# A change to a kernel

A Trainium2 kernel in raw Bass. Each change is traced through the code before it is run; then its result is given, and at the end why.

## The inputs

From the reference program:

~~~python
kernel_name = 'mk_seq_postln_d1_jaxref_r4_a7640d'
_drawn_inputs = setup_inputs
def setup_inputs(seed: int=0):
    np.random.seed(seed)
    _w = jnp.asarray
    def _L0_attn_setup():
        import jax, jax.numpy as jnp
        import numpy as np
        B, S, D, H = (2, 512, 512, 16)
        HD = D // H
        key = jax.random.key(seed)
        kx, kq, kk, kv, ko = jax.random.split(key, 5)
        scale = 1.0 / np.sqrt(D)
        return {'x': jax.random.normal(kx, (B, S, D), dtype=jnp.float32), 'wq': jax.random.normal(kq, (D, D), dtype=jnp.float32) * scale, 'wk': jax.random.normal(kk, (D, D), dtype=jnp.float32) * scale, 'wv': jax.random.normal(kv, (D, D), dtype=jnp.float32) * scale, 'wo': jax.random.normal(ko, (D, D), dtype=jnp.float32) * scale}
    _L0_attn_in = _L0_attn_setup()
    def _L0_ffn_setup():
        import jax, jax.numpy as jnp
        import numpy as np
        RANK = 64
        SCALING = 1.0 / RANK
        TEMPERATURE = 1.0
        key = jax.random.key(seed)
        k_x, k_a, k_b, k_w = jax.random.split(key, 4)
        B_, S, D = (4, 512, 512)
        E, R, O = (8, RANK, 512)
        x = jax.random.normal(k_x, (B_, S, D), dtype=jnp.float32)
        A = jax.random.normal(k_a, (E, R, D), dtype=jnp.float32) * (1.0 / np.sqrt(D))
        Bw = jax.random.normal(k_b, (E, O, R), dtype=jnp.float32) * 0.02
        Wr = jax.random.normal(k_w, (E, D), dtype=jnp.float32) * (1.0 / np.sqrt(D))
        br = jnp.zeros((E,), dtype=jnp.float32)
        return {'x': x, 'A': A, 'B': Bw, 'Wr': Wr, 'br': br}
    _L0_ffn_in = _L0_ffn_setup()
    _d = {'L0_attn_x': _L0_attn_in['x'], 'L0_attn_wq': _L0_attn_in['wq'], 'L0_attn_wk': _L0_attn_in['wk'], 'L0_attn_wv': _L0_attn_in['wv'], 'L0_attn_wo': _L0_attn_in['wo'], 'L0_ffn_A': _L0_ffn_in['A'], 'L0_ffn_B': _L0_ffn_in['B'], 'L0_ffn_Wr': _L0_ffn_in['Wr'], 'L0_ffn_br': _L0_ffn_in['br']}
    _x0 = _d['L0_attn_x']
    _d['L0_attn_x'] = jax.random.normal(jax.random.fold_in(jax.random.key(seed), 1), (4, 1024, 512), dtype=_x0.dtype)
    del _x0
    return _d
def setup_inputs(seed=0):
    import zlib
    import numpy as np
    out = dict(_drawn_inputs(seed))
    spreads = {'L0_ffn_br': (0.0, 0.8)}
    factors = {'L0_ffn_A': 8.0, 'L0_ffn_B': 8.0, 'L0_ffn_Wr': 8.0}
    for name, (base, spread) in spreads.items():
        noise = np.random.default_rng([zlib.crc32(name.encode()), seed]).standard_normal(out[name].shape)
        drawn = base * np.exp(spread * noise) if base else spread * noise
        out[name] = jnp.asarray(drawn.astype(out[name].dtype))
    for name, factor in factors.items():
        out[name] = (out[name] * factor).astype(out[name].dtype)
    return out
~~~

## The kernel

This version passes the check below. Parts that the changes do not touch are left out, as marked.

~~~python
from contextlib import ExitStack
import concourse.bass as bass
from concourse import mybir
def build_attention_lora_moe_block(nc, xT, x, wqT, wkT, wvT, woT, aT, bT, wrT, br, out):
    f32, f32r = mybir.dt.float32, mybir.dt.float32r
    ALU, ACT, AX = mybir.AluOpType, mybir.ActivationFunctionType, mybir.AxisListType
    D, TOK = xT.shape
    B, S, _ = x.shape
    E = br.shape[1]
    R = aT.shape[1] // E
    HD = 32
    H = D // HD
    KT = D // 128
    KB = S // 128
    PAIRS = H // 2
    QUADS = H // 4
    UNITS = 2 * KB
    HALVES = 2 * UNITS
    SLOTS = B * PAIRS
    LAST = SLOTS - 1
    MAXES = 4 * KB
# ... lines 22 to 25 left out
    MAX_AT = 26
# ... lines 27 to 33 left out
    PASSES = 3
# ... lines 35 to 45 left out
    CHUNKS = {"qk": PASSES * KT, "v": PASSES * KT, "o": KT, "part": KT - 1, "h": PASSES * KT, "z": PASSES * KT, "t1": 1, "t2": 1,
# ... lines 47 to 78 left out
    for batch in range(B):
        at, final = PAIRS * batch, batch + 1 == B
        if batch == 0:
# ... lines 82 to 88 left out
        else:
            whole = 1 if batch == 1 else 4
            outputs = tiles("o", batch - 1, 0, KB)
            first = 0 if batch == 1 else 2
            PLAN[at] = tiles("v", batch, whole, KB - whole) + outputs[:first]
            PLAN[at + 1] = outputs[first:6 + first]
            if final:
                PLAN[at + 1].insert(-1, ("t1", KB * (batch - 1)))
            fill = qks(batch + 1, 0, 14) if not final else []
            for n, pieces in enumerate(spread(outputs[6 + first:] + expert_pieces(batch - 1, fill), [1] * 5)):
                PLAN[at + 2 + n] = pieces
            if not final:
                TO[at + 7], FROM[at + PAIRS] = 24, 6
            PLAN[at + 7] = tiles("part", 0, 0, 4) if final else qks(batch + 1, 14, 2) + tiles("v", batch + 1, 0, 4)
    OPENING = qks(0, 0, 4) + tiles("v", 0, 0, 6) + [("max_t", 0)] + tiles("v", 0, 6, 2)
    EARLY = {("v", n, PASSES * kt + PASSES - 1): 1 + (n > 2) for n in range(1, 6) for kt in range(KT)}
    FIRST_MAXES = [2 * KB * i + 2 * qb for i in range(2) for qb in range(KB // 2)]
    FIRST_MAXES += [m for m in range(MAXES) if m not in FIRST_MAXES]
    AT, ENDS = {}, {}
    ORDER = [piece for piece in OPENING if piece[0] != "max_t"]
    def apart(chunks):
        for chunk in [chunk for chunk in chunks if chunk[0] == "lg"]:
            middle = ("h", chunk[1], PASSES * KT // 2)
            if middle in chunks:
                chunks.remove(chunk)
                chunks.insert(chunks.index(middle), chunk)
        return chunks
    for s in range(SLOTS):
        chunks = apart([(kind, n, c) for kind, n in PLAN[s] for c in range(CHUNKS[kind])])
        begin, end, spent, total = FROM.get(s, 0), TO.get(s, HALVES), 0, sum(cost(kind) for kind, _, _ in chunks)
        for kind, n, c in chunks:
            half = HALVES * s + begin + int((end - begin) * (spent + cost(kind) / 2) / total)
            AT.setdefault(half, []).append((kind, n, c))
            if c + 1 == CHUNKS[kind]:
                ENDS.setdefault(half, []).append((kind, n))
            spent += cost(kind)
        ORDER += [piece for piece in PLAN[s] if piece[0] not in SHORT]
    LOAD_X, X_HIGH, X_PASS, X_LOW, KEEP_X, AGAIN_X = {}, {}, {}, {}, {}, {}
    for batch in range(1, B):
        for turn in range(2):
            c = turn if batch == 1 else 1 - turn
            if batch == 1:
                load, first, step = HALVES * 3 + (1, 9)[c], HALVES * 3 + 10 + 9 * c, 2
            elif turn == 0:
                load, first, step = HALVES * (PAIRS * (batch - 1) + 1) + 3, HALVES * (PAIRS * (batch - 1) + 1) + 11, 4
            else:
                load = 1 + max(half for half, done in ENDS.items() if ("qk", 16 * batch + 7) in done)
                first, step = load + 6, 3
# ... lines 137 to 143 stand in the diff
                    KEEP_X[place + 8] = batch, kt
        if batch > 1:
            for t in range(KB // 2):
                AGAIN_X[HALVES * PAIRS * batch + (-3, 2, 5, 8)[t]] = batch, t
    SPLIT_AT, WR_AT = {"a": HALVES * 4, "b": HALVES * 5 + 28}, HALVES * 2 + 20
    ITEMS, made = {}, MAXES
    for half in range(HALVES * SLOTS):
        s, h = divmod(half, HALVES)
        if s < 2:
            late = 5 * s
            until = MAXES * (s + 1) + min(MAXES, max(0, MAXES * (h + 1 - late) // (MAX_AT - 3 * (s == 0) - late)))
            if s and h >= MAX_AT:
                until += 2 * (h + 1 - MAX_AT)
        else:
            until = half + 1 + MAXES + 2 * LEAD
        ITEMS[half] = range(made, max(made, min(until, MAXES * SLOTS)))
        made = ITEMS[half].stop
    def second(s):
        return s % 2 == 1 and (s < PAIRS - 1 or s > PAIRS * (B - 1))
    def tail(s):
        return s < PAIRS or s % PAIRS == PAIRS - 1
    def adds(s):
# ... lines 166 to 172 stand in the diff
    BEGIN = {}
    for half, chunks in AT.items():
        for kind, n, c in chunks:
            if c == 0:
                BEGIN[kind, n] = half
    FIXED = [HALVES * s + MAX_AT for s in range(LAST)] + [HALVES * s + den_at(s) for s in range(1, SLOTS)]
    def move(piece, low, high):
        others = FIXED + [half for other, half in PLACE.items() if other[0] in ("t1", "t2", "lg") and other != piece]
        old = PLACE[piece]
        new = min(range(low, high + 1), default=old,
                  key=lambda half: (10 * sum(max(0, APART - abs(half - other)) for other in others) + abs(half - old), half))
        if new != old:
            AT[old].remove((*piece, 0))
            ENDS[old].remove(piece)
            AT.setdefault(new, []).append((*piece, 0))
            ENDS.setdefault(new, []).insert(0, piece)
            PLACE[piece] = new
    for n in range(KB * (B - 1)):
        move(("t1", n), PLACE["t1", n], min(PLACE["t1", n] + 4, BEGIN["h", n] - 4))
        move(("lg", n), PLACE["t1", n] + 4, PLACE["h", n] - 2)
        move(("t2", n), PLACE["t2", n], min(PLACE["t2", n] + 3, BEGIN["z", n] - 4))
    TURNS, TURN, FREES, frees = [], {}, {}, 0
    def next_turn(what):
        TURN[what], FREES[what] = len(TURNS), frees + (what[0] not in SHORT)
        TURNS.append(what)
        return FREES[what]
    for g in range(MAXES):
        frees = next_turn(("max", g))
# ... lines 201 to 210 stand in the diff
            batch, turn, kt = X_PASS[half]
            frees = next_turn(("xi", 2 * KT * batch + KT * turn + kt))
# ... lines 213 to 218 stand in the diff
    CLOSING += [("t1", FIRST + 1), ("o", FIRST + 7), ("lg", FIRST + 1)]
    for t in range(KB - 1):
        CLOSING.append(("t2", FIRST + t))
        CLOSING.append(("h", FIRST + t + 1))
        if t + 2 < KB:
            CLOSING.append(("t1", FIRST + t + 2))
            CLOSING.append(("z", FIRST + t))
            CLOSING.append(("lg", FIRST + t + 2))
    FINAL_T2, FINAL_Z = ("t2", FIRST + KB - 1), ("z", FIRST + KB - 2)
    CLOSING += [FINAL_T2, FINAL_Z, ("z", FIRST + KB - 1)]
    NORM, NORMS = {}, []
    for batch in range(B):
        for kind in ("o", "z"):
            for t in range(0, KB, 2):
                alone = (batch, kind, t) == (B - 1, "z", KB - 2)
                for group in ([(t, 1), (t + 1, 1)] if alone else [(t, 2)]):
                    NORMS.append(group)
                    for m in range(group[1]):
                        NORM[kind, KB * batch + group[0] + m] = len(NORMS) - 1
    def ends(half, kind):
        return [n for k, n in ENDS.get(half, ()) if k == kind]
    ctx = ExitStack()
    with ctx:
        def sb(name, shape, dt=f32):
            return ctx.enter_context(nc.sbuf_tensor(name, shape, dt))
        def twins(name, shape):
            with nc.sbuf_tensor(name + "_f", shape, f32) as plain:
                pass
            return plain, sb(name, shape, f32r)
        def ps(name):
            return ctx.enter_context(nc.psum_tensor(name, [128, 512], f32))
        def sem(name):
            return ctx.enter_context(nc.semaphore(name))
        qk_d = nc.dram_tensor("qk_parts", (B, 4, D, S), f32).ap()
        wqk_d = nc.dram_tensor("wqk_parts", (SLICES, 128, 2, KT * 128), f32).ap()
        wv_d, a_d, b_d = (nc.dram_tensor(n, (128, 2, KT, D), f32).ap() for n in ("wv_parts", "a_parts", "b_parts"))
        x_d = nc.dram_tensor("x_parts", (B - 2, 128, 2, KT, 512), f32).ap()
        den_d = nc.dram_tensor("den_parts", (SLOTS, 4, 512), f32).ap()
        wqk_f, wqk_s = twins("wqk_s", [128, 2, 2, KT, 128])
        (wide_f, wide), (wb_f, wb), wo_s = twins("wide", [128, 2, KT, D]), twins("wb", [128, 2, KT, D]), sb("wo_s", [128, KT, D])
        (wr_f, wr_s), br_s = twins("wr_s", [128, KT, 2, E]), sb("br_s", [128, E])
        xT_f, xT_s = twins("xT_s", [128, 2, KT, 512])
        split = sb("split", [128, 2, 512], f32r)
        stack0, stack1 = sb("stack0", [128, 3, 2, S], f32r), sb("stack1", [128, 2, 2, S], f32r)
# ... lines 263 to 281 left out
        x_hi, xi_ready, x_lo = sem("x_hi"), sem("xi_ready"), sem("x_lo")
        raw_loaded, slice_hi, slice_lo, slices_stored = [sem(f"raw_loaded{i}") for i in range(3)], sem("slice_hi"), sem("slice_lo"), sem("slices_stored")
# ... lines 284 to 296 left out
        mx_ready, mx_done, comb_done = sem("mx_ready"), sem("mx_done"), sem("comb_done")
# ... lines 298 to 301 left out
        norm_done = sem("norm_done")
# ... lines 303 to 309 left out
        FREED_BY = {"qk": lo_done, "v": v_done, "o": o_added, "part": part_added, "h": hm_done, "z": z_added, "t1": yT_done,
                    "t2": hmT_done, "lg": eq_done, "xi": x_lo}
# ... lines 312 to 314 left out
        for turn, piece in enumerate(TURNS):
            BANK[piece] = mx[turn % NMX]
# ... lines 317 to 327 left out
        def sums(s):
            if not second(s):
                return Psum[:, :, :]
            if s < PAIRS:
                return wo_s[:, :, :].rearrange("p (i a) d -> p i (a d)", i=2)
            return wqk_f[:, :, :, :, :].rearrange("p i a k n -> p i (a k n)")
        def raw_slice(j, place):
            g, kind = j // 2, j % 2
            return place[:, KT * kind:KT * kind + KT, 128 * g:128 * g + 128]
# ... lines 337 to 344 left out
        def x_half(b, c):
            return (wb_f, wb) if b < 2 and c else (xT_f, xT_s)
        def res(b):
            return x_tail if b + 1 == B else r[:, :, :]
        def den_half(s):
            return HALVES * (s + 1) + den_at(s + 1)
        def norm_half(s):
            return HALVES * (s + 2) + 4 if s and s % PAIRS == 0 else den_half(s) + 13
        def summed(v):
            p, k = divmod(v, UNITS)
            if p == LAST:
# ... lines 356 to 360 left out
        def _(sp):
# ... lines 362 to 378 left out
            def load_wo():
                sp.wait_ge(den_done, PAIRS - 2)
# ... lines 381 to 387 left out
            def load_parts(q, i, at, signal):
                b, h = q // PAIRS, 2 * (q % PAIRS) + i
# ... lines 390 to 398 left out
            def load_stack(q, i):
                b, g = q // PAIRS, q % PAIRS // 2
# ... lines 401 to 403 left out
                if free >= 0:
                    sp.wait_ge(sc_ready, HALVES * (free + 1))
                load_parts(q, i, slice(0, S), (loaded0[q % 3], loaded1[q % 2])[i])
            def load_max(q):
                sp.wait_ge(mx_done, FREES["max_t", q])
# ... lines 409 to 429 left out
            for m in range(2 * KT):
# ... lines 431 to 433 left out
                sp.dma_start(x_half(0, c)[0][:, 1, kt, :], xT_v[:, kt, 512 * c:512 * c + 512]).then_inc(x_first[m], 16)
# ... lines 435 to 445 left out
            for half in range(HALVES * SLOTS):
                s, h = divmod(half, HALVES)
                b, p = divmod(s, PAIRS)
# ... lines 449 to 467 left out
                if h == 2 and s == PAIRS - 1:
                    load_wo()
                for after, job in ((1, spread_den), (8, store_rec), (9, load_rden)):
                    if s and h == den_at(s) + after:
                        job(s - 1)
                if h == MAX_AT + 1 and s < LAST:
# ... lines 474 to 478 left out
        def _(pool):
# ... lines 480 to 495 left out
            def add(s, k):
                unit, i = UNITS * s + k, k % 2
                so_far = ADDS_BEFORE[s] + (k // 2 - 1 if s == LAST else k - 3)
                pool.wait_ge(exp_done, 2 * unit + 2)
                if k < 4:
                    if k == 2:
                        before = [q for q in range(s) if second(q) == second(s)]
                        if before:
                            pool.wait_ge(den_done, before[-1] + 1)
                        if s == PAIRS * (B - 1) + 1:
# ... lines 506 to 522 left out
            def normalise(s, added, deviations, lows):
                b, p = divmod(s, PAIRS)
# ... lines 525 to 527 left out
                if lows:
                    pool.wait_ge(x_lo, lows)
# ... lines 530 to 543 left out
            def x_low(b, turn, kt):
                pool.wait_ge(x_hi, 2 * KT * b + KT * turn + kt + 1)
                pool.tensor_tensor(xT_s[:, 1, kt, :], xT_f[:, 1, kt, :], xT_s[:, 0, kt, :].bitcast(f32), ALU.subtract).then_inc(x_lo, 1)
            def ab_low(n, kt):
                pool.wait_ge(ab_hi, KT * n + kt + 1)
                pool.tensor_tensor(r_s[:, KT + kt, :], r[:, KT + kt, :], r_s[:, kt, :].bitcast(f32), ALU.subtract).then_inc(ab_lo, 1)
            added = deviations = lows = 0
            for half in range(HALVES * SLOTS):
                s, h = divmod(half, HALVES)
                for kind in ("o", "z"):
                    for n in ends(half - 2, kind):
                        if n % 2:
                            deviation(NORM[kind, n])
                            deviations += 1
                for back in (1, 2):
                    if s >= back and norm_half(s - back) == half:
                        normalise(s - back, added, deviations, lows)
                if h % 2 and 2 <= h // 2 < adds(s) + 2 and (s < LAST or h % 4 == 1):
                    add(s, h // 2)
                    added += 1
                if half in X_LOW and X_LOW[half][0] > 1:
                    x_low(*X_LOW[half])
                    batch, turn, kt = X_LOW[half]
                    lows = 2 * KT * batch + KT * turn + kt + 1
                if half == WR_AT + 1:
                    pool.wait_ge(wr_hi, 1)
                    pool.tensor_tensor(wr_s[:, :, 1, :], wr_f[:, :, 1, :], wr_s[:, :, 0, :].bitcast(f32), ALU.subtract).then_inc(wr_lo, 1)
                for n, place in enumerate(SPLIT_AT.values()):
                    if half in range(place + 4, place + 4 + 4 * KT, 4):
                        ab_low(n, (half - place) // 4 - 1)
            for group in range(NORM["o", FIRST], len(NORMS)):
                deviation(group)
        @block.tensor
        def _(pe):
            def take_turn(what):
                turn = TURN[what]
                if turn >= NMX:
                    old, n = TURNS[turn - NMX]
                    if old in SHORT:
                        pe.wait_ge(FREED_BY[old], n + 1)
                    else:
                        pe.wait_ge(mx_done, FREES[old, n])
                return BANK[what]
            def begin(piece, last):
                if not last and piece[0] in SHORT:
                    return take_turn(piece)
                late = BEFORE["last", piece] if last else BEFORE[piece]
                if late and late[0] == "den":
                    pe.wait_ge(rec_done, LAST + 4)
# ... lines 593 to 609 stand in the diff
                    j = load_of(n)
# ... lines 611 to 617 stand in the diff
                kt, (b, kb) = c // PASSES, divmod(n, KB)
                half, at = kb // 4, slice(128 * (kb % 4), 128 * (kb % 4) + 128)
                x_parts = x_half(b, half)[1]
                if c == 0:
                    if b > 1 and half:
                        pe.wait_ge(x_again[kb % 4], 16 * (b - 1))
                    else:
                        pe.wait_ge(x_lo, 2 * KT * b + KT * (half + 1 if b < 2 else 2))
                    if b > 1:
                        pe.wait_ge(wv_loaded, 16 * (b - 1))
                if n == 0 and c % PASSES == 0:
                    pe.wait_ge(wv_lo, kt + 1)
                done = one_of_three(bank[:, :], [x_parts[:, i, kt, at] for i in range(2)], [wide[:, i, kt, :] for i in range(2)], c)
                if c == PASSES * KT - 1:
                    done.then_inc(v_ready, 1)
            def o(n, kt, bank, only=False):
                t = n % KB
                if kt == 0 and n == 0:
                    pe.wait_ge(wo_loaded, 16)
                if t == 0:
                    pe.wait_ge(norm_done, 2 * PAIRS * (n // KB + 1))
                done = pe.matmul(bank[:, :], attT[:, kt, 128 * t:128 * t + 128], wo_s[:, kt, :],
                                 start=(kt == 0 or only), stop=(kt == KT - 1))
                if kt == KT - 1:
                    done.then_inc(o_ready, 1)
            def part(t, kt, bank):
                if t == 0 and kt == 0:
                    pe.wait_ge(norm_done, 2 * (SLOTS - 2))
                done = pe.matmul(bank[:, :], attT[:, kt, 128 * t:128 * t + 128], wo_s[:, kt, :],
                                 start=(kt == 0), stop=(kt == KT - 2))
                if kt == KT - 2:
                    done.then_inc(part_ready, 1)
            def t1(n, _, bank):
                pe.wait_ge(y_done, n + 1)
                for kt in range(KT):
                    done = pe.transpose(bank[:, 128 * kt:128 * kt + 128], res(n // KB)[:, n % KB, 128 * kt:128 * kt + 128], ident[:, :])
                done.then_inc(t1_ready, 1)
            def lg(n, _, bank):
                pe.wait_ge(yT_done, n + 1)
                if n == 0:
                    pe.wait_ge(wr_lo, 1)
                for kt in range(KT):
                    for i in range(2):
                        columns = (2 - i) * E
                        done = pe.matmul(bank[:, 0:columns], yT[:, i, 128 * kt:128 * kt + 128],
                                         wr_s[:, kt, :, :].rearrange("p a e -> p (a e)")[:, 0:columns],
                                         start=(kt == 0 and i == 0), stop=(kt == KT - 1 and i == 1))
                done.then_inc(lg_ready, 1)
            def h(n, c, bank):
                kt, at = c // PASSES, slice(128 * (c // PASSES), 128 * (c // PASSES) + 128)
# ... lines 668 to 670 left out
                done = one_of_three(bank[:, :], [yT[:, i, at] for i in range(2)], [wide[:, i, kt, :] for i in range(2)], c)
                if c == PASSES * KT - 1:
                    done.then_inc(h_ready, 1)
            def t2(n, _, bank):
                pe.wait_ge(hm_done, n + 1)
                for kt in range(KT):
                    done = pe.transpose(bank[:, 128 * kt:128 * kt + 128], hm[:, 128 * kt:128 * kt + 128], ident[:, :])
                done.then_inc(t2_ready, 1)
            def z(n, c, bank):
                kt, at = c // PASSES, slice(128 * (c // PASSES), 128 * (c // PASSES) + 128)
# ... lines 681 to 683 left out
                done = one_of_three(bank[:, :], [hm_parts(n)[:, i, at] for i in range(2)], [wb[:, i, kt, :] for i in range(2)], c)
                if c == PASSES * KT - 1:
                    done.then_inc(z_ready, 1)
            def den(s, _, bank=None):
                if bank is None:
                    bank = take_turn(("den", s))
                pe.wait_ge(add_done, ADDS_BEFORE[s + 1])
                if s == LAST:
                    pe.wait_ge(last_added, adds(s) // 2)
                for n in range(1 + tail(s)):
                    for c in range(2):
                        for i in range(2):
                            at = HD * (2 * c + i)
                            block = P[:, (UNITS * (s + 1) - 2 + i) % NP, :] if n else sums(s)[:, i, :]
                            done = pe.matmul(bank[at:at + HD, :], ones[:, :], block[:, 512 * c:512 * c + 512],
                                             start=(n == 0), stop=(n == tail(s)))
                done.then_inc(den_done, 1)
            def max_t(q):
                pe.wait_ge(comb_done, q + 1)
                bank = take_turn(("max_t", q))
                pe.transpose(bank[0:2 * KB, 0:128], mm[:, :, :].rearrange("p i a -> p (i a)"), ident[:, :]).then_inc(mt_ready, 1)
            def xi(b, c, kt):
# ... lines 706 to 708 left out
                pe.wait_ge(x_hi, 2 * KT * b + KT * c + kt + 1)
                pe.matmul(bank[:, :], ident_r[:, :], x_half(b, c)[1][:, 0, kt, :], start=True, stop=True).then_inc(xi_ready, 1)
            KIND = {"qk": qk, "v": v, "o": o, "part": part, "t1": t1, "lg": lg, "h": h, "t2": t2, "z": z, "den": den}
            def max_item(g):
                q, m = divmod(g, MAXES)
                if q == 0:
                    m = FIRST_MAXES[m]
                if g == 0:
                    pe.wait_ge(const_ready, CONSTS)
                    pe.wait_ge(ones_rows, 2)
                i, qb, c = m // (2 * KB), m // 2 % KB, m % 2
                if q == 0:
                    pe.wait_ge(first_half[i], 48)
                if (g >= KB if q == 0 else m % (2 * KB) == 0):
                    pe.wait_ge((loaded0[q % 3], loaded1[q % 2])[i], 48 * (q // (3, 2)[i] + 1))
                bank = take_turn(("max", g))
                pe.matmul(bank[:, :], stack(q, i)[0:3 * HD, 1, 128 * qb:128 * qb + 128],
                          stack(q, i)[0:3 * HD, 0, 512 * c:512 * c + 512], start=True, stop=True).then_inc(mx_ready, 1)
            def score(unit, c):
                s, k = divmod(unit, UNITS)
                kb, i = k // 2, k % 2
                if k == 0 and c == 0:
                    pe.wait_ge(m_loaded, 64 * (s + 1))
                if unit:
                    pe.wait_ge(exp_done, 2 * unit + c - 1)
                pe.matmul(sc[c][:, :], stack(s, i)[0:KS, 0, 128 * kb:128 * kb + 128],
                          stack(s, i)[0:KS, 1, 512 * c:512 * c + 512], start=True, stop=True).then_inc(sc_ready, 1)
            def out_block(s, kb):
                pe.wait_ge(exp_done, 2 * (UNITS * s + 2 * kb + 2))
                if s % PAIRS == 0:
                    pe.wait_ge(v_done, KB * (s // PAIRS) + kb + 1)
                if kb == 0 and s:
                    pe.wait_ge(pv_copied, s)
                for c in range(2):
                    for i in range(2):
                        at, head = HD * (2 * c + i), 2 * (s % PAIRS) + i
                        done = pe.matmul(pv[at:at + HD, :], V[:, kb, HD * head:HD * head + HD],
                                         P[:, (UNITS * s + 2 * kb + i) % NP, 512 * c:512 * c + 512],
                                         start=(kb == 0), stop=(kb == KB - 1))
                done.then_inc(pv_done, 1)
            early = iter(range(MAXES))
            for piece in OPENING:
                kind, n = piece
                if kind == "max_t":
                    max_t(n)
                    continue
                bank = begin(piece, False)
                for c in range(CHUNKS[kind]):
                    KIND[kind](n, c, bank)
                    for _ in range(EARLY.get((kind, n, c), 0)):
                        max_item(next(early))
            for half in range(HALVES * SLOTS):
# ... lines 761 to 770 stand in the diff
                    for kb in blocks(s - 1, UNITS + k):
                        if kb < KB:
                            out_block(s - 1, kb)
                if c == 1:
                    for kb in blocks(s, k):
                        out_block(s, kb)
                if half in X_PASS:
                    xi(*X_PASS[half])
# ... lines 779 to 784 stand in the diff
            pe.wait_ge(mx_done, max(FREES.values()))
            for piece in CLOSING:
                kind, n = piece
                if piece == FINAL_T2:
                    ahead = begin(FINAL_Z, True)
                    for c in range(CHUNKS["z"] // 2):
                        z(FINAL_Z[1], c, ahead)
                if piece == FINAL_Z:
                    for c in range(CHUNKS["z"] // 2, CHUNKS["z"]):
                        z(n, c, ahead)
                    continue
                bank = begin(piece, True)
                if kind == "o":
                    o(n, KT - 1, bank, True)
                else:
                    for c in range(CHUNKS[kind]):
                        KIND[kind](n, c, bank)
        @block.scalar
        def _(act):
            for kind, source in enumerate((wqT, wkT)):
                act.dma_start(r[:, KT * kind:KT * kind + KT, 0:128], source.rearrange("(k p) n -> p k n", p=128)[:, :, 0:128]) \
                    .then_inc(raw_loaded[0], 16)
            xT_w = xT.rearrange("(k p) t -> p k t", p=128)
            def load_x(b, c):
                if b > 1 and c == 0:
                    act.wait_ge(x_kept, 16 * KT * (b - 1))
                    act.wait_ge(qk_ready, 16 * b + 8)
                elif b:
                    act.wait_ge(qk_ready, 16 * b)
                    act.wait_ge(v_ready, KB * b)
                act.dma_start(x_half(b, c)[0][:, 1, :, :], xT_w[:, :, S * b + 512 * c:S * b + 512 * c + 512]).then_inc(x_loaded[c], 16)
            def keep_x(b, kt):
                act.wait_ge(x_lo, 2 * KT * b + kt + 1)
                act.dma_start(x_d[b - 2, :, :, kt, :], xT_s[:, :, kt, :].bitcast(f32)).then_inc(x_kept, 16)
            def again_x(b, t):
                act.wait_ge(qk_ready, 16 * (b + 1))
                act.wait_ge(v_ready, KB * b + KB // 2)
                at = slice(128 * t, 128 * t + 128)
                act.dma_start(xT_s[:, :, :, at].bitcast(f32), x_d[b - 2][:, :, :, at]).then_inc(x_again[t], 16)
            def load_raw_ab(n):
                act.wait_ge(slices_stored, 32 * SLICES)
                act.wait_ge(qk_ready, 16)
                if n:
                    act.wait_ge(ab_stored, 16 * KT)
# ... lines 829 to 832 left out
            def load_res(b):
# ... lines 834 to 836 left out
                elif b:
# ... lines 838 to 854 left out
            def x_high(b, turn, kt):
                c = turn if b < 2 else 1 - turn
                plain, rounded = x_half(b, c)
# ... lines 858 to 861 left out
                act.activation(rounded[:, 0, kt, :], plain[:, 1, kt, :], ACT.Copy).then_inc(x_hi, 1)
# ... lines 863 to 865 left out
            def slice_high(j):
                act.wait_ge(raw_loaded[min(j // 2, 2)], 32)
                act.activation(slice_parts(j)[0], raw_slice(j, r), ACT.Copy).then_inc(slice_hi, 1)
# ... lines 869 to 887 left out
            def copy_v(n):
                act.wait_ge(v_ready, n + 1)
                if n >= KB:
                    act.wait_ge(pv_done, KB * (PAIRS * (n // KB) - 1) + n % KB + 1)
# ... lines 892 to 897 left out
            def copy_max(q):
# ... lines 899 to 901 left out
                act.activation(mrow[:, 0, :], BANK["max_t", q][0:2 * KB, 0:128], ACT.Copy).then_inc(mhi_done, 1)
# ... lines 903 to 909 left out
            def copy_hmT(n, bank):
# ... lines 911 to 914 left out
                elif n:
# ... lines 916 to 953 left out
            for half in range(HALVES * SLOTS):
# ... lines 955 to 957 left out
                b, p, h = s // PAIRS, s % PAIRS, half % HALVES
# ... lines 959 to 972 left out
                for n, place in enumerate(SPLIT_AT.values()):
                    if half == place - 8:
                        load_raw_ab(n)
                    if half in range(place + 20, place + 20 + 4 * KT, 4):
                        store_ab(n, (half - place) // 4 - 5)
                if half % HALVES == MAX_AT and s < LAST:
# ... lines 979 to 983 left out
                for kind, n in ENDS.get(half, ()):
                    if kind == "qk":
                        hi_part(n)
                    elif kind == "v":
                        copy_v(n)
                    elif kind == "t1":
                        copy_yT(n, BANK[kind, n])
                    elif kind == "t2":
                        copy_hmT(n, BANK[kind, n])
                if half in X_HIGH:
                    x_high(*X_HIGH[half])
# ... lines 995 to 998 left out
                for n, place in enumerate(SPLIT_AT.values()):
                    if half in range(place, place + 4 * KT, 4):
                        ab_high(n, (half - place) // 4)
# ... lines 1002 to 1006 left out
            copy_out(LAST)
            for kind, n in CLOSING:
# ... lines 1009 to 1014 left out
                elif kind == "lg":
                    softmax_sum(n)
                elif kind == "t2":
# ... lines 1018 to 1024 left out
        def _(dve):
            def max_item(g):
                q, m = divmod(g, MAXES)
                at = m if q else FIRST_MAXES[m]
                dve.wait_ge(mx_ready, g + 1)
                dve.tensor_reduce(mxc[:, q % 2, at:at + 1], BANK["max", g][:, :], AX.X, ALU.max).then_inc(mx_done, 1)
                if m == MAXES - 1:
                    dve.wait_ge(mx_done, FREES["max", g])
                    if q:
                        dve.wait_ge(mt_ready, q)
                    dve.tensor_reduce(mm[:, :, :], mxc[:, q % 2, :].rearrange("p (i a c) -> p i a c", i=2, c=2), AX.X,
                                      ALU.max, negate=True).then_inc(comb_done, 1)
            def max_lo(q):
                dve.wait_ge(mhi_done, q + 1)
                dve.tensor_tensor(mrow[:, 1, :], BANK["max_t", q][0:2 * KB, 0:128], mrow[:, 0, :].bitcast(f32),
                                  ALU.subtract).then_inc(mx_done, 1)
            def x_low(c, kt):
                plain, rounded = x_half(0, c)
                dve.wait_ge(x_hi, KT * c + kt + 1)
                dve.tensor_tensor(rounded[:, 1, kt, :], plain[:, 1, kt, :], rounded[:, 0, kt, :].bitcast(f32), ALU.subtract).then_inc(x_lo, 1)
            def x_low_passed(b, c, kt):
                n, (plain, rounded) = 2 * KT * b + KT * c + kt, x_half(b, c)
                dve.wait_ge(x_loaded[c], 16 * b)
                dve.wait_ge(xi_ready, n - 2 * KT + 1)
                dve.tensor_tensor(rounded[:, 1, kt, :], plain[:, 1, kt, :], BANK["xi", n][:, :], ALU.subtract).then_inc(x_lo, 1)
# ... lines 1050 to 1056 left out
            def slice_low(j):
                high, low = slice_parts(j)
                dve.wait_ge(slice_hi, j + 1)
# ... lines 1060 to 1063 left out
            def copy_den(s):
                dve.wait_ge(den_done, s + 1)
                if s:
                    dve.wait_ge(norm_done, 2 * s)
                dve.tensor_copy(den_s[:, :], BANK["den", s][:, :]).then_inc(mx_done, 1)
# ... lines 1069 to 1077 left out
            def last_add(k):
                unit = UNITS * LAST + k
                before = [q for q in range(LAST) if second(q) == second(LAST)]
                dve.wait_ge(exp_done, 2 * unit + 2)
                if k == 3:
                    dve.wait_ge(den_done, before[-1] + 1)
                    dve.tensor_tensor(sums(LAST)[:, 1, :], P[:, (unit - 2) % NP, :], P[:, unit % NP, :], ALU.add).then_inc(last_added, 1)
                else:
                    dve.wait_ge(last_added, k // 2 - 1)
                    dve.tensor_tensor(sums(LAST)[:, 1, :], sums(LAST)[:, 1, :], P[:, unit % NP, :], ALU.add).then_inc(last_added, 1)
            def last_normalise(c, bank):
                p = PAIRS - 1
                if c == 0:
                    dve.wait_ge(den_done, SLOTS)
                    dve.wait_ge(norm_done, 2 * LAST)
                    for n in range(4):
                        dve.reciprocal(den_s[:, 128 * n:128 * n + 128], bank[:, 128 * n:128 * n + 128]).then_inc(rec_done, 1)
                    dve.wait_ge(rec_done, LAST + 4)
                    dve.wait_ge(pv_copied, SLOTS)
                dve.tensor_tensor(attT[64 * (p % 2):64 * (p % 2) + 64, p // 2, 512 * c:512 * c + 512],
                                  pv_s[64 * c:64 * c + 64, LAST % 2, :], den_s[64 * c:64 * c + 64, :], ALU.mult).then_inc(norm_done, 1)
# ... lines 1099 to 1150 left out
                if n > 3:
                    dve.wait_ge(z_added, n - 3)
                dve.reciprocal(lrec[:, n % 4:n % 4 + 1], lsum[:, n % 2:n % 2 + 1]).then_inc(lrec_done, 1)
            def masked(n, bank):
                dve.wait_ge(h_ready, n + 1)
                if n:
                    dve.wait_ge(t2_ready, n)
                dve.wait_ge(eqm_done, n + 1)
                dve.scalar_tensor_tensor(out=hm[:, :].rearrange("p (e r) -> p e r", e=E),
                                         in0=eq[:, :].unsqueeze(2).to_broadcast([128, E, R]), scalar=eqm[:, :],
                                         in1=bank[:, :].rearrange("p (e r) -> p e r", e=E),
                                         op0=ALU.is_equal, op1=ALU.mult).then_inc(hm_done, 1)
            dve.memset(ones[:, :], 1.0).then_inc(const_ready, 1)
            for e in range(E):
                dve.memset(rank[:, e:e + 1], float(E - e)).then_inc(const_ready, 1)
            early = iter(range(MAXES))
            slice_low(0)
            for m in range(KT):
                x_low(m // KT, m % KT)
            slice_low(1)
            for m in range(KT, KT + 2):
                x_low(m // KT, m % KT)
            lo_part(0)
            for m in range(KT + 2, 2 * KT):
                x_low(m // KT, m % KT)
            lo_part(1)
            dve.wait_ge(const_ready, CONSTS)
            for kt in range(KT):
                wv_low(kt)
            lo_part(2)
            lo_part(3)
            for n in range(1, 6):
                for c in range(CHUNKS["v"]):
                    for _ in range(EARLY.get(("v", n, c), 0)):
                        max_item(next(early))
                if n < 3:
                    slice_low(1 + n)
            max_lo(0)
            for j in range(4, SLICES):
                slice_low(j)
            for half in range(HALVES * SLOTS):
                s, h = divmod(half, HALVES)
                for kind, n in ENDS.get(half - 1, ()):
                    if kind == "t1":
# ... lines 1195 to 1200 stand in the diff
                    max_lo(s + 1)
                if half in X_LOW and X_LOW[half][0] == 1:
                    x_low_passed(*X_LOW[half])
                for kind, n in ENDS.get(half - 1, ()):
                    bank = BANK[kind, n]
                    if kind == "qk":
                        lo_part(n)
                    elif kind == "part":
                        add_part(n, bank)
                    elif kind == "o":
                        add_attention(n, bank)
                    elif kind == "z":
                        add_experts(n, bank)
                    elif kind == "h":
# ... lines 1215 to 1222 stand in the diff
                    reciprocal(s - 1)
                if s == LAST and h % 4 == 3 and 3 <= h // 2 < adds(s) + 2:
                    last_add(h // 2)
            for t in ends(HALVES * SLOTS - 1, "part"):
                add_part(t, BANK["part", t])
            for kind, n in CLOSING:
                bank = BANK["last", (kind, n)]
                if kind == "den":
                    for c in range(2):
                        last_normalise(c, bank)
                elif kind == "part":
                    add_part(n, bank)
                elif kind == "o":
                    add_attention(n, bank)
                elif kind == "t1":
                    yT_low(n, bank)
                elif kind == "lg":
                    largest_logit(n, bank)
                elif kind == "h":
                    inverse_sum(n)
                    masked(n, bank)
                elif kind == "t2":
                    hmT_low(n, bank)
                elif kind == "z":
                    add_experts(n, bank)
def kernel(L0_attn_x, L0_attn_wq, L0_attn_wk, L0_attn_wv, L0_attn_wo, L0_ffn_A, L0_ffn_B, L0_ffn_Wr, L0_ffn_br):
    import numpy as np
    import concourse.bacc as bacc
    from concourse.bass_utils import run_bass_kernel_spmd
    x = np.asarray(L0_attn_x)
    d = x.shape[-1]
    e, r = L0_ffn_A.shape[:2]
    arrays = {
        "xT": np.ascontiguousarray(x.reshape(-1, d).T),
        "x": np.ascontiguousarray(x),
        "wqT": np.ascontiguousarray(np.asarray(L0_attn_wq).T),
        "wkT": np.ascontiguousarray(np.asarray(L0_attn_wk).T),
        "wvT": np.ascontiguousarray(np.asarray(L0_attn_wv).T),
        "woT": np.ascontiguousarray(np.asarray(L0_attn_wo).T),
        "aT": np.ascontiguousarray(np.asarray(L0_ffn_A).reshape(e * r, d).T),
        "bT": np.ascontiguousarray(np.asarray(L0_ffn_B).transpose(0, 2, 1).reshape(e * r, d)),
        "wrT": np.ascontiguousarray(np.asarray(L0_ffn_Wr).T),
        "br": np.ascontiguousarray(np.asarray(L0_ffn_br).reshape(1, e)),
    }
# ... lines 1267 to 1272 left out
~~~

## The check

Each version is built for the chip and then run in the instruction-level simulator with its race detector on. The run must end, and the outputs must be finite and agree with the reference within bounds. A version can fail by a data race, a semaphore race, a deadlock, NaN or inf, wrong values, a read of memory that it has not written, or a refusal by the build. The simulator fills memory that was never written with NaN and refuses most reads of bytes that still belong to an earlier tile. The race detector takes semaphore waits and drains, with what follows from them, as order. Queue order serves between TensorE's matmuls and transposes, except in the row-tile case below; on another engine it does not order a compute instruction's write after an earlier compute instruction's read, whatever the distance. It also counts as data races, when nothing orders them, two engines on one PSUM bank and 32-partition quadrant, reads included; two matmuls from different row tiles of one tiling mode into one bank and quadrant; and two Pool instructions in which different Q7 cores both read or both write the same 16 partitions, the cores being counted from each operand's start partition. A wait on an engine's compute instruction covers its earlier compute instructions. Most reads of SBUF or PSUM bytes last written under another tensor's name are refused, padding included.

## Change 1, to the kernel above

~~~diff
--- before.py
+++ after.py
@@ -137,7 +137,7 @@
             LOAD_X[load] = batch, c
             for kt in range(KT):
                 place = first + step * kt
-                X_HIGH[place - 3 * (batch == 1)] = X_LOW[place + 1] = batch, turn, kt
+                X_HIGH[place - 3 * (batch == 1)] = X_LOW[place + (batch > 1)] = batch, turn, kt
                 if batch == 1:
                     X_PASS[place] = batch, turn, kt
                 elif turn == 0:
@@ -166,7 +166,7 @@
         return UNITS - 2 - 2 * tail(s)
     ADDS_BEFORE = [sum(adds(q) // (1 + (q == LAST)) for q in range(s)) for s in range(SLOTS + 1)]
     def den_at(s):
-        return 6 if 4 < s < PAIRS or PAIRS < s < LAST - 7 and s % PAIRS in (1, 3, 5) else 3 if tail(s - 1) else 11 if second(s) != second(s - 1) or s % PAIRS == 2 else 3
+        return 6 if s == 3 or 4 < s < PAIRS or PAIRS < s < LAST - 7 and s % PAIRS in (1, 3, 5) else 3 if tail(s - 1) else 11 if second(s) != second(s - 1) or s % PAIRS == 2 else 3
     def blocks(s, k):
         return ((k - 5) // 2, (k - 3) // 2) if k % 4 == 1 and k >= 5 else ()
     PLACE = {piece: half for half, pieces in ENDS.items() for piece in pieces}
@@ -201,10 +201,6 @@
     frees = next_turn(("max_t", 0))
     for half in range(HALVES * SLOTS):
         s, h = divmod(half, HALVES)
-        for g in ITEMS[half]:
-            frees = next_turn(("max", g))
-        if h == MAX_AT and s < LAST:
-            frees = next_turn(("max_t", s + 1))
         if s and h == den_at(s):
             frees = next_turn(("den", s - 1))
         if half in X_PASS:
@@ -213,6 +209,10 @@
         for kind, n, _ in AT.get(half, ()):
             if kind in SHORT:
                 frees = next_turn((kind, n))
+        for g in ITEMS[half]:
+            frees = next_turn(("max", g))
+        if h == MAX_AT and s < LAST:
+            frees = next_turn(("max_t", s + 1))
     FIRST = KB * (B - 1)
     CLOSING = [("part", KB - 4), ("den", LAST), ("part", KB - 3), ("part", KB - 2)] + [("o", FIRST + t) for t in range(4)]
     CLOSING += [("part", KB - 1), ("t1", FIRST), ("o", FIRST + 4), ("o", FIRST + 5), ("lg", FIRST), ("o", FIRST + 6), ("h", FIRST)]
@@ -593,17 +593,25 @@
                 elif late:
                     pe.wait_ge(FREED_BY[late[0]], late[1] + 1)
                 return BANK["last", piece] if last else BANK[piece]
-            def one_of_three(bank, weights, moving, c):
-                i, j = ((0, 0), (0, 1), (1, 0))[c % PASSES]
+            def one_of_three(bank, weights, moving, c, kind_of=None):
+                i, j = ((0, 0), (0, 1), (1, 0))[c % PASSES if kind_of is None else kind_of]
                 return pe.matmul(bank, weights[i], moving[j], start=(c == 0), stop=(c == PASSES * KT - 1))
             def qk(n, c, bank):
                 kt, (b, g, kind, half) = c // PASSES, piece_of(n)
-                x_parts = x_half(b, half)[1]
-                if c % PASSES == 0 and (b == 0 or kt == 0):
+                x_parts, kind_of = x_half(b, half)[1], c % PASSES
+                if n < 2:
+                    kt, kind_of = c % KT, (0, 2, 1)[c // KT]
+                    if kind_of == 0:
+                        pe.wait_ge(x_hi, kt + 1)
+                    elif kind_of == 1:
+                        pe.wait_ge(x_lo, kt + 1)
+                elif c % PASSES == 0 and (b == 0 or kt == 0):
                     turn = half if b < 2 else 1 - half
                     pe.wait_ge(x_lo, 2 * KT * b + KT * turn + (KT if b else kt + 1))
                 if b == 0:
-                    if c == 0:
+                    if c == 0 and n < 2:
+                        pe.wait_ge(slice_hi, 2 * g + kind + 1)
+                    if c == (KT if n < 2 else 0):
                         pe.wait_ge(slice_lo, 2 * g + kind + 1)
                     weights = [part[:, kt, :] for part in slice_parts(2 * g + kind)]
                 else:
@@ -611,7 +619,7 @@
                     if c == 0:
                         pe.wait_ge(wqk_loaded[j % 2], 16 * (j // 2 - SLICES // 2 + 1))
                     weights = [wqk_s[:, j % 2, i, kt, :] for i in range(2)]
-                done = one_of_three(bank[:, :], weights, [x_parts[:, i, kt, :] for i in range(2)], c)
+                done = one_of_three(bank[:, :], weights, [x_parts[:, i, kt, :] for i in range(2)], c, kind_of)
                 if c == PASSES * KT - 1:
                     done.then_inc(qk_ready, 1)
             def v(n, c, bank):
@@ -761,10 +769,6 @@
                 unit, c = divmod(half, 2)
                 s, k = divmod(unit, UNITS)
                 score(unit, c)
-                for g in ITEMS[half]:
-                    max_item(g)
-                if half % HALVES == MAX_AT and s < LAST:
-                    max_t(s + 1)
                 if s and half % HALVES == den_at(s):
                     den(s - 1, 0)
                 if c == 1 and s:
@@ -779,6 +783,10 @@
                 for kind, n, chunk in AT.get(half, ()):
                     bank = begin((kind, n), False) if chunk == 0 else BANK[kind, n]
                     KIND[kind](n, chunk, bank)
+                for g in ITEMS[half]:
+                    max_item(g)
+                if half % HALVES == MAX_AT and s < LAST:
+                    max_t(s + 1)
             for kb in blocks(LAST, UNITS + 1):
                 out_block(LAST, kb)
             pe.wait_ge(exp_done, 2 * UNITS * SLOTS)
@@ -1195,6 +1203,8 @@
                         yT_low(n, BANK[kind, n])
                     elif kind == "t2":
                         hmT_low(n, BANK[kind, n])
+                if s and h == den_at(s):
+                    copy_den(s - 1)
                 for g in ITEMS[half]:
                     max_item(g)
                 if h == MAX_AT and s < LAST:
@@ -1215,8 +1225,6 @@
                         masked(n, bank)
                 for n in ends(half, "lg"):
                     largest_logit(n, BANK["lg", n])
-                if s and h == den_at(s):
-                    copy_den(s - 1)
                 for n in ends(half - 6, "lg"):
                     inverse_sum(n)
                 if s and h == den_at(s) + 7:
~~~

### Trace

**Step 1, hunks in order.**
- `X_LOW[place + (batch > 1)]`: batch 1's low part of x moves from half `place + 1` to `place` (xT_s or wb, `x_lo`).
- `den_at`: slot 3 gives 6 instead of 3. This shifts `den(2)`, `copy_den(2)`, the SP jobs, `reciprocal(2)` and `norm_half(2)`.
- TURNS: within a half the order becomes den, xi, short pieces, max items, max_t (banks `mx`, `FREES`).
- `one_of_three` takes `kind_of`; `qk` for n < 2 reorders its 12 passes and waits on `x_hi`, `slice_hi`, `slice_lo`, `x_lo`.
- PE loop: `max_item` and `max_t` move behind the AT chunks.
- DVE loop: `copy_den` moves in front of `max_item`.

**Step 2, qk(0), qk(1): is every product still formed once?** With KT = 4 and PASSES = 3, c runs 0..11. c = 0..3 gives kind 0, kt 0..3; c = 4..7 gives kind 2; c = 8..11 gives kind 1. The tuple `((0, 0), (0, 1), (1, 0))` makes these high×high, weight-low×x-high and weight-high×x-low. All twelve products occur once, with `start` at c = 0 and `stop` at 11. One bank holds the group, and here only `start` clears bits, so the sum is the same set of terms.

**Step 3, do its waits cover its reads?**
- c = 0 waits `slice_hi >= 2g+kind+1` and `x_hi >= 1`; c = 1..3 wait `x_hi` 2..4.
- c = 4 waits `slice_lo`, covering `weights[1]`; the moving high parts are already covered.
- c = 8..11 wait `x_lo` 1..4, covering the low parts.

The counts hold if pieces 0 and 1 use token half 0; `piece_of` is left out. The DVE opening runs `slice_low(0)`, `x_low` 0..3, `slice_low(1)`, then `x_low` 4 and 5. This fits piece 1 being the other weight of the same half. Nothing printed contradicts half 0. Later pieces keep their old waits.

**Step 4, turn order against PE order.** A middle half on PE now runs score, den, output blocks, xi, AT chunks, max items, max_t. TURNS are laid as den, xi, AT shorts, max, max_t. These match, so each bank is taken in list order.

**Step 5, does `mx_done` still count what FREES says?** Its loop incrementers on DVE are `copy_den`, `max_item` and `max_lo`. FREES counts den, then items, then max_t in a half. DVE now runs `copy_den`, the items, then `max_lo`. The self-wait `dve.wait_ge(mx_done, FREES["max", g])` for a last item counts the dens laid before it in TURNS, which have already been issued ahead. Left after the items, `copy_den` would have starved it; the move closes this.

**Step 6, can `copy_den` in front hang?** It waits `den_done`, and PE's `den` precedes the max items of that half. Its `norm_done >= 2*s` needs `normalise(s-1)`. For s = 9, normalise(8) sits at 32·10+4, and `den_at(10)` = 11 since `s % PAIRS == 2`. For s = 3, normalise(2) sits at 32·3+6+13 = 115 and `copy_den(3)` at 32·4+3 = 131. Both are in order.

**Step 7, den_at(3) = 6.** `den(2)` runs at half 102. Pool's slot 4 adds wait `den_done` for before[-1] = 2, that is 3, and are issued at half 133 or later. Slot 3 uses the `wo_s` sums and waits for slot 1. The exp waits on P are left out, but 6 is the value already given to slots 5 to 7, which are also tail slots. reciprocal at 109, store at 110 and load at 111 precede normalise at 115.

**Step 8, xi and the earlier x_low.** Batch 1 has places 106, 108, 110, 112 and 115, 117, 119, 121. At 106 PE does `xi`, then the max item. DVE does the max item, then `x_low_passed`, which waits `xi_ready >= n-7`; n = 8 needs 1, which is already issued. The reuse of the bank waits `x_lo >= n+1`, and 8 from batch 0 plus 1 meets it. With about one item per half, the item taking this bank again is at 107 or later even for a ring of two, so x_low at 106 is ahead of it. At 121, x_high is at 118, so `x_hi` can arrive. It is consistent.

**Step 9, can chunks ahead of max items make a cycle?** DVE does the work of a piece that ended in half H−1 during half H, after `max_item` of H. PE now issues that item after H's chunks. If a chunk in H waits on such work, both stop. Where might this occur?
- t1: `yT_low` stands before the items on DVE, so no cycle comes from it.
- lg: `largest_logit` works in the half of lg itself, one half earlier than the case feared.
- lg is at least t1+4, and lg is at most h−2.
- Work banks: a begin waits for the earlier user of its bank. Pieces of 12 chunks at roughly 2 per half span several halves. An `o` has 4 chunks; in slot 16, 4 v and 2 o give 56 chunks in 32 halves.
- t2 waits `hm_done` from `masked`, done in end(h)+1 after the items. A t2 in exactly end(h)+1 would hang. The order made by `expert_pieces` and BEFORE is left out; `move` only pushes t2 later. This stays open, without a printed line that makes it happen.

**Step 10, max_t and ACT.** `copy_max` at half 26 waits `mt_ready`, now after that half's chunks. Those chunks wait on ACT work of earlier halves, which is ahead on ACT. `max_lo` then follows on DVE. `max_t` still follows the items whose `comb_done` it needs.

**Step 11, short banks.** A t1 in H is followed by the max item in H, and by den or max in H+1. Its `yT_done` comes at the front of DVE's H+1, ahead of the items there. An lg is freed in H by `largest_logit`. `FIXED` keeps shorts away from den and max_t halves where it can. No wait runs backwards.

**Step 12, weighing.** The reorderings agree across TURNS, PE and DVE, and the qk waits cover each operand. The open risks are a cycle through t2 or a work bank (Step 9), then the hidden `piece_of`. The riskiest new access is the early read of x high parts in `qk`, closed by `pe.wait_ge(x_hi, kt + 1)`. The forecast is a pass, with deadlock as the likeliest failure.

Verdict before the run: it passes the check (chance of passing: 73 in 100).

### Result

The version passed the check.

## Why change 1 passed

A near version failed with a data race:

~~~text
PsumBankConflict: PSUM bank conflict (core 0): PE WRITE(mx1) and the earlier DVE READ(mx1) both use PSUM bank 3, partitions 0-31, and nothing orders them: the earlier instruction is DVE instruction #201 and engine PE is only synchronized with DVE instructions through #200.
Prior Instruction I-17027 : DVE TensorCopy wait:S[norm_done]>=4 out=[dt.float32@den_s_set:[[512, 128], [1, 512]]] in=[dt.float32@mx1_set:[[512, 128], [1, 512]]]  update:S[mx_done]++1
[cut]
~~~

From that version to this one:

~~~diff
--- before.py
+++ after.py
@@ -1204,4 +1204,6 @@
                     elif kind == "t2":
                         hmT_low(n, BANK[kind, n])
+                if s and h == den_at(s):
+                    copy_den(s - 1)
                 for g in ITEMS[half]:
                     max_item(g)
@@ -1224,6 +1226,4 @@
                 for n in ends(half, "lg"):
                     largest_logit(n, BANK["lg", n])
-                if s and h == den_at(s):
-                    copy_den(s - 1)
                 for n in ends(half - 6, "lg"):
                     inverse_sum(n)
~~~

The place most easily broken is the count on `mx_done`. TURNS now gives a half's `den` its number before the half's max items, so FREES promises that `copy_den` increments first. PE's `pe.wait_ge(mx_done, FREES[old, n])` only counts; it cannot tell whose increment arrived. DVE keeps the promise because `copy_den(s - 1)` now stands before `for g in ITEMS[half]:`.

The near version left `copy_den` after the items. An item's `tensor_reduce` then raised `mx_done` to the number meant for den, and PE could write the bank while the copy still read it. The message fits: the DVE TensorCopy into `den_s_set`, #201, is uncovered, and PE is synchronized only through #200. Its `norm_done` >= 4 equals `2 * s` for s = 2, so this is `copy_den(2)`, placed at half 32·3 + 6 = 102 by the new `den_at`. That #200 is the half's max item is likely; the message does not name it.

The rule comes from code and message: PE's count must follow DVE's order of increments. The message and the Trainium skill's PSUM page agree that two engines on one bank and quadrant must be ordered. Before the change, TURNS and DVE both put the items first, so the counts matched there too.

On a chip. No chip run of this version is shown, and a pass in the simulator leaves that open.

The trace in hindsight. The forecast was right. Step 5 decided it, finding that FREES and DVE must increment in one order, but it named the wrong consequence: "Left after the items, copy_den would have starved it". That self-wait stands only under `if m == MAXES - 1`; the near run met a bank race on PE's wait instead. Step 9 is false in "56 chunks in 32 halves": `FROM[at + PAIRS]` is 6 for slot 16, so 26 halves remain, about 2.2 chunks each on average. Step 12 ranked the `x_hi` read riskiest, not this count.

The pass settles Step 9's open cycle through t2 or a work bank, and Step 3's guess about `piece_of`, for this build in the simulator. Steps 10 and 11 also rested partly on left-out lines.

To carry over. When a change reorders jobs whose completions share one counting semaphore, check that the consumer's precomputed counts list the jobs in the order in which the producing engine increments; a swapped pair can let a wait pass early.
